# A change to a kernel

A Trainium2 kernel in Tile. Each change is traced through the code before it is run; then its result is given, and at the end why.

## The inputs

The reference program's inputs, by name, type and shape:

~~~text
L0_attn_x: float32 [32, 256, 128]
L0_attn_Wq: float32 [128, 128]
L0_attn_bq: float32 [128]
L0_attn_Wk: float32 [128, 128]
L0_attn_bk: float32 [128]
L0_attn_Wv: float32 [128, 128]
L0_attn_bv: float32 [128]
L0_attn_Wo: float32 [128, 128]
L0_attn_bo: float32 [128]
L0_ffn_w1_w: float32 [512, 128]
L0_ffn_w1_s: float32 [512]
L0_ffn_w2_w: float32 [512, 128]
L0_ffn_w2_s: float32 [512]
L0_ffn_h1_w: float32 [512, 512]
L0_ffn_h1_s: float32 [512]
L0_ffn_h2_w: float32 [512, 512]
L0_ffn_h2_s: float32 [512]
L0_ffn_w3_w: float32 [128, 512]
L0_ffn_w3_s: float32 [128]
~~~

## The kernel

This version passes the check below.

~~~python
from contextlib import ExitStack
import concourse.bass as bass
import concourse.tile as tile
from concourse import mybir
from concourse.masks import make_identity
from concourse._compat import with_exitstack
F32 = mybir.dt.float32
F32R = mybir.dt.float32r
BF16 = mybir.dt.bfloat16
I32 = mybir.dt.int32
AF = mybir.ActivationFunctionType
ALU = mybir.AluOpType
AX = mybir.AxisListType
PSUM = bass.MemoryType.PSUM
P = 128
B, T, D = 32, 256, 128
H, HD = 16, 8
W = 8
PAIRING, ROWS1, ROWS2 = 2, 62, 64
G, C = 4, 4
LEAD = 3
VHEAD = HD + 1
VSLOT = 3 * VHEAD
VCOLS = H // 2 * VSLOT + 32 + VHEAD - VSLOT
HID = 512
KC = HID // P
NPAIR = B // 2
TOK = 2 * T
NT = TOK // P
BIG = -(2.0**100)
EPS = 1e-5
class InOrder:
    def __init__(self, tc, engine):
        self.tc, self.engine = tc, engine
    def __getattr__(self, name):
        call = getattr(self.engine, name)
        return lambda *args, **kw: self.tc.keep_in_program_order(call(*args, **kw))
@with_exitstack
def tile_attn_ffn(
    ctx: ExitStack,
    tc: tile.TileContext,
    x: bass.AP,
    wqT: bass.AP,
    wkT: bass.AP,
    wvT: bass.AP,
    woT: bass.AP,
    bq: bass.AP,
    bk: bass.AP,
    bv: bass.AP,
    bo: bass.AP,
    w1T: bass.AP,
    w2T: bass.AP,
    h1T: bass.AP,
    h2T: bass.AP,
    w3T: bass.AP,
    s1: bass.AP,
    s2: bass.AP,
    sh1: bass.AP,
    sh2: bass.AP,
    s3: bass.AP,
    out: bass.AP,
):
    nc = tc.nc
    pe, vec, act, sp = (InOrder(tc, e) for e in (nc.tensor, nc.vector, nc.scalar, nc.sync))
    const = ctx.enter_context(tc.tile_pool(name="const", bufs=1))
    xv = x.rearrange("(n t p) d -> n p t d", t=NT, p=P)
    ov = out.rearrange("(n t p) d -> n p t d", t=NT, p=P)
    enter = ctx.enter_context
    xin = [const.tile([P, NT, D], F32, name=f"x{i}") for i in range(4)]
    x1s = [const.tile([P, NT, D], F32, name=f"x1_{i}") for i in range(3)]
    stats = enter(tc.tile_pool(name="stats", bufs=3))
    xtp = enter(tc.tile_pool(name="xtp", bufs=1))
    hlp = enter(tc.tile_pool(name="hlp", bufs=1))
    mp = enter(tc.tile_pool(name="mp", bufs=2))
    def load_x(n):
        t = xin[n % 4]
        sp.dma_start(out=t, in_=xv[n])
        return t
    xs = {0: load_x(0)}
    qs = [const.tile([P, W, TOK], F32R, name=f"qs{i}") for i in range(2)]
    ks = [const.tile([P, W, TOK], F32R, name=f"ks{i}") for i in range(2)]
    vec.memset(qs[0].bitcast(F32), 0.0)
    ident = const.tile([P, P], F32, name="ident")
    make_identity(nc, ident)
    half = const.tile([P, NT], F32, name="half")
    nc.gpsimd.memset(half, -0.5)
    nc.gpsimd.memset(ks[0].bitcast(F32), 0.0)
    ident_b = const.tile([P, P], BF16, name="ident_b")
    nothing = const.tile([P, 1], F32, name="nothing")
    wq_sb = const.tile([P, D], F32, name="wq_sb")
    wk_sb = const.tile([P, D], F32, name="wk_sb")
    bq_sb = const.tile([P, 1], F32, name="bq_sb")
    bk_sb = const.tile([P, 1], F32, name="bk_sb")
    wv_sb = const.tile([P, D], F32, name="wv_sb")
    bv_sb = const.tile([P, D], F32, name="bv_sb")
    wo_sb = const.tile([P, D], F32, name="wo_sb")
    bo_sb = const.tile([P, D], F32, name="bo_sb")
    tri_q = const.tile([P, P], BF16, name="tri_q")
    sctx = ctx.enter_context(ExitStack())
    setup = sctx.enter_context(tc.tile_pool(name="setup", bufs=1))
    raws = []
    for src, w_bias, bias, nm, eng in (
        (wqT, bq_sb, bq, "q", act), (wkT, bk_sb, bk, "k", sp),
    ):
        raw = setup.tile([P, D], F32, name=f"raw{nm}")
        eng.dma_start(out=raw, in_=src)
        raws.append(raw)
        for p in range(2):
            eng.dma_start(
                out=w_bias[64 * p : 64 * p + 64, :],
                in_=bias.rearrange("(f p) d e -> p d e f", p=2)[p],
            )
    def prepare(func):
        act.activation(nothing, half[:, 0:1], func)
    prepare(AF.Identity)
    act.dma_start(out=wv_sb, in_=wvT)
    act.dma_start(out=bv_sb, in_=bv.to_broadcast([P, D]))
    act.dma_start(out=bo_sb, in_=bo.to_broadcast([P, D]))
    for a in range(G):
        act.dma_start(
            out=wo_sb[C * HD * a : C * HD * (a + 1), :],
            in_=woT[:, :, a, :].rearrange("c d o -> (c d) o"),
        )
    for raw, dst in zip(raws, (wq_sb, wk_sb)):
        vec.tensor_copy(
            dst.rearrange("i (p d g) -> i p d g", p=2, g=W),
            raw.rearrange("i (g p d) -> i p d g", p=2, g=W),
        )
    vec.tensor_scalar(wq_sb, wq_sb, HD**-0.5, None, ALU.mult)
    vec.tensor_scalar(bq_sb, bq_sb, HD**-0.5, None, ALU.mult)
    def constants(step, one, value, lo, hi, nm):
        t = setup.tile([4, TOK], F32, name=nm)
        nc.gpsimd.iota(
            t, pattern=[[0, 2], [step, T]], base=0, channel_multiplier=0,
            allow_small_or_imprecise_dtypes=True,
        )
        nc.gpsimd.affine_select(
            out=t, in_=t, pattern=[[0, TOK]], base=1, channel_multiplier=-1,
            compare_op=ALU.is_ge, fill=0.0,
        )
        nc.gpsimd.affine_select(
            out=t, in_=t, pattern=[[0, TOK]], base=-one, channel_multiplier=1,
            compare_op=ALU.not_equal, fill=1.0,
        )
        u = setup.tile([4, TOK], F32, name=nm + "_mask")
        nc.gpsimd.memset(u, value)
        nc.gpsimd.affine_select(
            out=u, in_=u, pattern=[[0, 2], [1, T]], base=2 * P - lo, channel_multiplier=-P,
            compare_op=ALU.is_ge, fill=0.0,
        )
        nc.gpsimd.affine_select(
            out=u, in_=u, pattern=[[0, 2], [-1, T]], base=hi - 2 * P, channel_multiplier=P,
            compare_op=ALU.is_ge, fill=0.0,
        )
        nc.gpsimd.tensor_tensor(t, t, u, ALU.add)
        return t
    ones = setup.tile([2, TOK], F32, name="ones")
    nc.gpsimd.memset(ones, 1.0)
    const_rows = {
        "q": constants(-1, 0, 1.0, 0, 63, "qconst"),
        "k": constants(1, 1, BIG, 64, 127, "kconst"),
    }
    def stack_rows(dst, r, rows, eng):
        for p in range(2):
            eng.dma_start(
                out=dst.bitcast(F32)[64 * p + r : 64 * p + r + 2, :, :],
                in_=rows.unsqueeze(1).to_broadcast([2, W, TOK]),
            )
    def stack_constants(dst, nm, eng):
        for e in range(2):
            stack_rows(dst, W * e, const_rows[nm][2 * e : 2 * e + 2, :], eng)
    make_identity(nc, ident_b)
    nc.gpsimd.memset(tri_q, 0.0)
    nc.gpsimd.affine_select(
        out=tri_q, in_=tri_q, pattern=[[-1, P]], base=0, channel_multiplier=1,
        compare_op=ALU.is_ge, fill=BIG,
    )
    vaug = []
    for i in range(2):
        t = const.tile([P, NT, VCOLS], F32, name=f"vaug{i}")
        nc.gpsimd.memset(t, 0.0)
        for e in range(2):
            at = 2 * e * VHEAD + HD
            nc.gpsimd.memset(t[:, :, at : H // 2 * VSLOT : VSLOT], 1.0)
        vaug.append(t)
    layers = (
        ("w1", w1T, 1, HID), ("w2", w2T, 1, HID), ("h1", h1T, KC, HID), ("h2", h2T, KC, HID),
        ("w3", w3T, KC, D),
    )
    near = {
        nm: const.tile([P, k, o], F32R, name=f"{nm}_near") for nm, _, k, o in layers
    }
    sc = {}
    for nm in ("s1", "s2", "sh1", "sh2"):
        sc[nm] = const.tile([P, KC], F32, name=nm)
    sc["s3"] = const.tile([P, 1], F32, name="s3")
    def load_layers(pool):
        got = {}
        for nm, src, k, o in layers:
            got[nm] = pool.tile([P, k, o], F32, name=f"{nm}_sb")
            sp.dma_start(out=got[nm], in_=src.rearrange("(k p) o -> p k o", p=P))
        return got
    def load_scales():
        for dst, src in (
            (sc["s1"], s1), (sc["s2"], s2), (sc["sh1"], sh1), (sc["sh2"], sh2),
            (sc["s3"], s3.rearrange("o d -> d o")),
        ):
            sp.dma_start(out=dst, in_=src)
    def layernorm(y, dst, nm):
        st = stats.tile([P, NT, 6], F32, name=f"st{nm}", tag="st")
        mv = stats.tile([P, NT, 2], F32, name=f"mv{nm}", tag="mv")
        rs = stats.tile([P, NT], F32, name=f"rs{nm}", tag="rs")
        for t in range(NT):
            vec.bn_stats(st[:, t, :], y[:, t, :])
        for t in range(NT):
            vec.bn_aggr(mv[:, t, :], st[:, t, :])
        vec.tensor_scalar(rs, mv[:, :, 1], EPS, None, ALU.add)
        nc.gpsimd.tensor_tensor(rs, rs, half, ALU.pow)
        yield
        for t in range(NT):
            vec.tensor_scalar(
                dst[:, t, :], y[:, t, :], mv[:, t, 0:1], rs[:, t : t + 1], ALU.subtract, ALU.mult
            )
    ps_s = enter(tc.tile_pool(name="ps_s", bufs=3, space=PSUM))
    ps_w = enter(tc.tile_pool(name="ps_w", bufs=2, space=PSUM))
    def work(nm):
        return ps_w.tile([P, 512], F32, name=nm, tag="work")
    def two(nm):
        return ps_s.tile([P, 2, 512], F32, name=nm, tag="s")
    pairs = {}
    def halves(n, ps, bias, nm):
        pool = setup if n == 1 else hlp
        hi = pool.tile([P, TOK], F32R, name=f"{nm}hi_{n}", tag=f"{nm}hi")
        act.activation(hi, ps, AF.Identity, bias=bias)
        lo = pool.tile([P, TOK], F32R, name=f"{nm}lo_{n}", tag=f"{nm}lo")
        vec.scalar_tensor_tensor(
            lo, ps, bias, hi.bitcast(F32), ALU.add, ALU.subtract
        )
        return hi, lo
    def stack(n, nm, eng=sp):
        for r, part in {
            "q": ((0, 0), (1, 0), (2, 1), (3, 1)), "k": ((0, 0), (2, 0), (1, 1), (3, 1))
        }[nm]:
            eng.dma_start(
                out=pairs[n][nm][PAIRING + r :: W, :, :].bitcast(F32),
                in_=pairs[n][nm + "s"][part].bitcast(F32),
            )
    def project(n):
        xn = xs[n]
        if n + 1 < NPAIR:
            xs[n + 1] = load_x(n + 1)
        pt = work(f"pxT_{n}")
        for t in range(NT):
            pe.transpose(pt[:, t * P : (t + 1) * P], xn[:, t, :], ident)
        xT = xtp.tile([P, TOK], F32, name=f"xT_{n}", tag="xT", bufs=2)
        vec.tensor_copy(xT, pt)
        for t in range(NT):
            nc.gpsimd.tensor_tensor(xn[:, t, :], xn[:, t, :], bo_sb, ALU.add)
        yield
        pq = work(f"pq_{n}")
        pe.matmul(pq, lhsT=wq_sb, rhs=xT, start=True, stop=True)
        q = halves(n, pq, bq_sb, "q")
        yield
        pk = work(f"pk_{n}")
        pe.matmul(pk, lhsT=wk_sb, rhs=xT, start=True, stop=True)
        k = halves(n, pk, bk_sb, "k")
        m = mp.tile([P, 2, 2, H], F32, name=f"m_{n}", tag="m")
        pairs[n] = dict(
            q=qs[n % 2], k=ks[n % 2], qs=q, ks=k, m=m, xT=xT, xb=xs.pop(n)
        )
    def project_values(n):
        xT, v = pairs[n]["xT"], vaug[n % 2]
        pairs[n]["v"] = v
        pv = work(f"pv_{n}")
        for t in range(NT):
            pe.matmul(
                pv[:, t * D : (t + 1) * D], lhsT=xT[:, t * P : (t + 1) * P], rhs=wv_sb,
                start=True, stop=True,
            )
        to = v[:, :, 0 : H // 2 * VSLOT].rearrange("p t (r c k) -> p t r c k", r=2, c=C)
        src = pv.rearrange("p (t r e c d) -> p t r e c d", t=NT, r=2, e=2, c=C)
        bias = bv_sb.rearrange("p (r e c d) -> p r e c d", r=2, e=2, c=C)
        for r in range(2):
            for e in range(2):
                vec.tensor_tensor(
                    to[:, :, r, :, 2 * e * VHEAD : 2 * e * VHEAD + HD], src[:, :, r, e],
                    bias[:, r, e].unsqueeze(1).to_broadcast([P, NT, C, HD]), ALU.add,
                )
    def mask(s, p, first, count):
        rows = slice(64 * p, 64 * p + 64)
        for f in range(2):
            pe.matmul(
                s[64 * f : 64 * f + 64, :, first + 64 * f : first + 64 * f + 64],
                lhsT=ident_b[rows, rows],
                rhs=tri_q[rows, rows].unsqueeze(1).to_broadcast([64, count, 64]),
                start=False, stop=True, tile_position=(64 * p, 64 * f),
            )
    def row_maxima(n, i):
        q, k, m = (pairs[n][w] for w in "qkm")
        mv = m.rearrange("i b c (p g) -> i p g b c", p=2)
        a, part = divmod(i, 3)
        if part < 2:
            g = 2 * a + part
            s = two(f"s1_{n}_{g}").rearrange("i p (b j) -> i p b j", b=2)
            for b in range(2):
                for p in range(2):
                    rows = slice(64 * p, 64 * p + ROWS1)
                    pe.matmul(
                        s[:, p, b, :], lhsT=q[rows, g, b * T + P : (b + 1) * T],
                        rhs=k[rows, g, b * T : (b + 1) * T], start=(b == 0), stop=False,
                    )
            for p in range(2):
                mask(s[:, p], p, P, 2)
            vec.tensor_reduce(mv[:, :, g, :, 1], s, AX.X, ALU.max, negate=True)
            return
        s = two(f"s1_{n}_{a}d").rearrange("i p (h b j) -> i p h b j", h=2, b=2)
        for h in range(2):
            for b in range(2):
                for p in range(2):
                    rows = slice(64 * p, 64 * p + ROWS1)
                    i0 = b * T
                    pe.matmul(
                        s[:, p, h, b, :], lhsT=q[rows, 2 * a + h, i0 : i0 + P],
                        rhs=k[rows, 2 * a + h, i0 : i0 + P],
                        start=(h == 0 and b == 0), stop=False,
                    )
        for p in range(2):
            mask(s[:, p].rearrange("i h b j -> i (h b) j"), p, 0, 4)
        vec.tensor_reduce(
            mv[:, :, 2 * a : 2 * a + 2, :, 0], s, AX.X, ALU.max, negate=True
        )
    def maxima_to_rows(n):
        q, m = pairs[n]["q"], pairs[n]["m"]
        pm = work(f"pm_{n}")
        for t in range(NT):
            pe.transpose(pm[0:H, t * P : (t + 1) * P], m[:, t // 2, t % 2, :], ident)
        hi = mp.tile([H, TOK], F32R, name=f"mhi_{n}", tag="mhi", bufs=1)
        act.copy(hi, pm[0:H, :])
        lo = mp.tile([H, TOK], F32R, name=f"mlo_{n}", tag="mlo", bufs=1)
        vec.tensor_tensor(lo, pm[0:H, :], hi.bitcast(F32), ALU.subtract)
        for p in range(2):
            for r, part in enumerate((hi, lo)):
                at = 64 * p + ROWS1 + r
                sp.dma_start(
                    out=q[at : at + 1, :, :].bitcast(F32),
                    in_=part[W * p : W * (p + 1), :].bitcast(F32),
                )
    def weigh(n, i):
        q, k = (pairs[n][w] for w in "qk")
        a, part = divmod(i, 3)
        es = pairs[n].setdefault(("e", a), [])
        if part < 2:
            g = 2 * a + part
            s = two(f"s2_{n}_{g}").rearrange("j p (b i) -> j p b i", b=2)
            for b in range(2):
                for p in range(2):
                    rows = slice(64 * p, 64 * p + ROWS2)
                    pe.matmul(
                        s[:, p, b, :], lhsT=k[rows, g, b * T : b * T + P],
                        rhs=q[rows, g, b * T : (b + 1) * T], start=(b == 0), stop=(b == 1),
                    )
            e = ep.tile([P, 2, 2, T], F32, name=f"e_{n}_{g}", tag="e")
            on_diagonal = e[:, :, :, 0:P].rearrange("j p b i -> j (p b) i")
        else:
            s = two(f"s2_{n}_{a}d").rearrange("j p (h b i) -> j p h b i", h=2, b=2)
            for h in range(2):
                for b in range(2):
                    for p in range(2):
                        rows = slice(64 * p, 64 * p + ROWS2)
                        j0 = b * T + P
                        pe.matmul(
                            s[:, p, h, b, :], lhsT=k[rows, 2 * a + h, j0 : j0 + P],
                            rhs=q[rows, 2 * a + h, j0 : j0 + P],
                            start=(h == 0 and b == 0), stop=(h == 1 and b == 1),
                        )
            e = ep.tile([P, 2, 2, 2, P], F32, name=f"e_{n}_{a}d", tag="e")
            on_diagonal = e.rearrange("j p h b i -> j (p h b) i")
        act.activation(e, s, AF.Exp)
        nc.gpsimd.affine_select(
            out=on_diagonal, in_=on_diagonal, pattern=[[0, on_diagonal.shape[1]], [1, P]],
            base=0, channel_multiplier=-1, compare_op=ALU.is_ge, fill=0.0,
        )
        es.append(e)
    def outputs(n, a):
        v = pairs[n]["v"]
        *first, second = pairs[n][("e", a)]
        r, e = divmod(a, 2)
        if e == 0:
            pairs[n]["pa"] = work(f"pa_{n}_{r}").rearrange("c (b i) -> c b i", b=2)
        pa = pairs[n]["pa"]
        for jc in range(2):
            for b in range(2):
                for c in range(C):
                    h, p = c // 2, c % 2
                    at = VSLOT * (C * r + c) + VHEAD * e
                    pe.matmul(
                        pa[32 * c : 32 * (c + 1), b, jc * P :],
                        lhsT=v[:, 2 * b + jc, at : at + 32],
                        rhs=second[:, p, h, b, :] if jc else first[h][:, p, b, :],
                        start=(e == b == jc == 0), stop=(e == b == jc == 1),
                        tile_position=(0, 32 * c),
                    )
            if jc == 0:
                yield
        if e == 0:
            return
        oT = op.tile([P, TOK], F32, name=f"oT_{n}_{r}", tag="oT", bufs=1)
        act.copy(oT, pa.rearrange("c b i -> c (b i)"))
        yield
        if r == 0:
            pairs[n]["on"] = op.tile([P, NT, D], F32, name=f"on_{n}", tag="on", bufs=1)
        on = pairs[n]["on"].rearrange("i t (r e c d) -> i t r e c d", r=2, e=2, c=C)
        po = work(f"pt_{n}_{r}").rearrange("i (t c k) -> i t c k", t=NT, c=C)
        for t in range(NT):
            pe.transpose(po[:, t].rearrange("i c k -> i (c k)"), oT[:, t * P : (t + 1) * P], ident)
        rec = mp.tile([P, NT, C, 2], F32, name=f"rec_{n}_{r}", tag="rec")
        vec.reciprocal(rec, po[:, :, :, HD : HD + VHEAD + 1 : VHEAD])
        for e in range(2):
            vec.tensor_tensor(
                on[:, :, r, e], po[:, :, :, VHEAD * e : VHEAD * e + HD],
                rec[:, :, :, e : e + 1].to_broadcast([P, NT, C, HD]), ALU.mult,
            )
    def finish(n):
        on = pairs[n]["on"]
        pt = work(f"pon_{n}")
        for t in range(NT):
            pe.transpose(pt[:, t * P : (t + 1) * P], on[:, t, :], ident)
        onT = op.tile([P, TOK], F32, name=f"onT_{n}", tag="onT", bufs=1)
        vec.tensor_copy(onT, pt)
        yield
        po = work(f"po_{n}")
        for t in range(NT):
            pe.matmul(
                po[:, t * D : (t + 1) * D], lhsT=onT[:, t * P : (t + 1) * P], rhs=wo_sb,
                start=True, stop=True,
            )
        y = pairs[n]["xb"]
        vec.tensor_tensor(y, po.rearrange("p (t d) -> p t d", d=D), y, ALU.add)
    def first_norm(n):
        x1 = x1s[n % 3]
        yield from layernorm(pairs[n]["xb"], x1, f"a_{n}")
        pairs[n] = dict(x1=x1)
    def turn(n, exact):
        pt = work(f"px1T_{n}")
        for t in range(NT):
            pe.transpose(pt[:, t * P : (t + 1) * P], pairs[n]["x1"][:, t, :], ident)
        x1T = xtp.tile([P, 2, TOK], F32R, name=f"x1T_{n}", tag="x1T")
        if exact:
            act.copy(x1T[:, 0, :], pt)
            vec.tensor_tensor(x1T[:, 1, :], pt, x1T[:, 0, :].bitcast(F32), ALU.subtract)
        else:
            x1T = x1T.bitcast(F32)
            vec.tensor_copy(x1T[:, 0, :], pt)
        pairs[n]["x1T"] = x1T
    def product(ps, w, parts, start, stop):
        for i, part in enumerate(parts):
            pe.matmul(
                ps, lhsT=w, rhs=part, start=start and i == 0,
                stop=stop and i == len(parts) - 1,
            )
    def feed(n, exact, ws, hp, gp):
        final = n == NPAIR - 1
        even, odd = ("odd", "even") if final else ("even", "odd")
        x1T = pairs[n]["x1T"]
        parts = range(2 if exact else 1)
        kind = F32R if exact else F32
        h = hp.tile([P, len(parts), KC, TOK], kind, name=f"h0_{n}", tag=even)
        for o in range(KC):
            cols = slice(o * P, (o + 1) * P)
            pab = two(f"pw_{n}_{o}")
            pa, pb = pab[:, 0, :], pab[:, 1, :]
            product(pa, ws["w1"][:, 0, cols], [x1T[:, i, :] for i in parts], True, True)
            product(pb, ws["w2"][:, 0, cols], [x1T[:, i, :] for i in parts], True, True)
            sg = gp.tile([P, TOK], F32, name=f"sg_{n}_{o}", tag="sg")
            act.activation(sg, pa, AF.Silu, scale=sc["s1"][:, o : o + 1])
            whole = gp.tile([P, TOK], F32, name=f"h0w_{n}_{o}", tag="whole") if exact else h[:, 0, o, :]
            vec.scalar_tensor_tensor(
                whole, pb, sc["s2"][:, o : o + 1], sg, ALU.mult, ALU.mult
            )
            if exact:
                vec.tensor_copy(h[:, 0, o, :], whole)
                (nc.gpsimd if o < (1 if final else 2) else vec).tensor_tensor(
                    h[:, 1, o, :], whole, h[:, 0, o, :].bitcast(F32), ALU.subtract
                )
            yield
        prepare(AF.Gelu)
        for w, s, nm, tag in (
            (ws["h1"], sc["sh1"], "odd", odd), (ws["h2"], sc["sh2"], "even", even)
        ):
            got = hp.tile([P, len(parts), KC, TOK], kind, name=f"h{nm}_{n}", tag=tag)
            for os in ((0, 1), (2,), (3,)):
                both = two(f"p{nm}_{n}_{os[0]}")
                ph = {o: both[:, o - os[0], :] for o in os}
                for ks in ((0, 1, 2), (3,)):
                    for o in os:
                        for k in ks:
                            product(
                                ph[o], w[:, k, o * P : (o + 1) * P],
                                [h[:, i, k, :] for i in parts], k == 0, k == KC - 1,
                            )
                for o in os:
                    yield
                    if not exact:
                        act.activation(got[:, 0, o, :], ph[o], AF.Gelu, scale=s[:, o : o + 1])
                        continue
                    whole = gp.tile([P, TOK], F32, name=f"{nm}w_{n}_{o}", tag="whole")
                    hi, lo = (got[:, i, o, :] for i in range(2))
                    hasty = nm == "even" and o == KC - 1
                    if not hasty:
                        act.activation(hi, ph[o], AF.Gelu, scale=s[:, o : o + 1])
                    act.activation(whole, ph[o], AF.Gelu, scale=s[:, o : o + 1])
                    if hasty:
                        vec.tensor_copy(hi, whole)
                    vec.tensor_tensor(lo, whole, hi.bitcast(F32), ALU.subtract)
            h = got
        if n < NPAIR - 2:
            prepare(AF.Exp)
        elif not final:
            prepare(AF.Silu)
        pairs[n]["h"] = h
    def inexact_weights():
        found = const.tile([P, 11], F32, name="found")
        at = 0
        for nm, *_ in layers:
            rows = [t[nm].rearrange("p k o -> p (k o)") for t in (loaded, near)]
            for c in range(0, rows[0].shape[1], HID):
                whole, part = (t[:, c : c + HID] for t in rows)
                act.copy(part, whole)
                differ = once.tile([P, HID], F32, name=f"differ_{at}", tag="differ")
                vec.scalar_tensor_tensor(
                    differ, whole, 1.0, part.bitcast(F32), ALU.mult, ALU.not_equal,
                    accum_out=found[:, at : at + 1],
                )
                at += 1
                yield
        ones_col = const.tile([P, 1], F32, name="ones_col")
        nc.gpsimd.memset(ones_col, 1.0)
        count = work("pcount")
        pe.matmul(count[0:1, 0:11], lhsT=ones_col, rhs=found, start=True, stop=True)
        total = const.tile([1, 1], F32, name="total")
        vec.tensor_reduce(total, count[0:1, 0:11], AX.X, ALU.add)
        number = const.tile([1, 1], I32, name="number")
        vec.tensor_copy(number, total)
        pairs["inexact"] = number
    def last(n, exact, ws, gp):
        h = pairs[n]["h"]
        pT = work(f"pw3_{n}")
        for k in range(KC):
            parts = [h[:, i, k, :] for i in range(2 if exact else 1)]
            product(pT, ws["w3"][:, k, :], parts, k == 0, k == KC - 1)
        yT = gp.tile([P, TOK], F32, name=f"yT_{n}", tag="sg")
        act.activation(yT, pT, AF.Copy, scale=sc["s3"])
        yield
        po = work(f"py_{n}").rearrange("p (t d) -> p t d", d=D)
        for t in range(NT):
            pe.transpose(po[:, t, :], yT[:, t * P : (t + 1) * P], ident)
        y = yp.tile([P, NT, D], F32, name=f"y2_{n}", tag="y")
        vec.tensor_tensor(y, po, pairs[n]["x1"], ALU.add)
        z = yp.tile([P, NT, D], F32, name=f"z_{n}", tag="z")
        yield
        yield from layernorm(y, z, f"f_{n}")
        sp.dma_start(out=ov[n], in_=z)
        del pairs[n]
    def run(gen):
        for _ in gen:
            pass
    for n in range(2):
        run(project(n))
        if n:
            vec.memset(qs[n].bitcast(F32), 0.0)
            nc.gpsimd.memset(ks[n].bitcast(F32), 0.0)
        for nm, dst, eng in (("q", qs[n], sp), ("k", ks[n], act)):
            stack(n, nm, eng)
            stack_constants(dst, nm, eng)
        project_values(n)
        stack_rows(ks[n], ROWS1, ones, act)
    sctx.close()
    ep = enter(tc.tile_pool(name="ep", bufs=5))
    op = enter(tc.tile_pool(name="op", bufs=2))
    yp = enter(tc.tile_pool(name="yp", bufs=2))
    lctx = ctx.enter_context(ExitStack())
    once = lctx.enter_context(tc.tile_pool(name="once", bufs=1))
    for i in range(3 * G):
        row_maxima(0, i)
    maxima_to_rows(0)
    loaded = load_layers(once)
    load_scales()
    for i in range(LEAD):
        row_maxima(1, i)
    def step(n, exact=None, ws=None, hp=None, gp=None):
        side = iter(())
        settling = (
            last(n - 2, exact, ws, gp) if n > 1 else first_norm(0) if n else inexact_weights()
        )
        ahead = project(n + 2) if n + 2 < NPAIR else iter(())
        for i in range(3 * G):
            weigh(n, i)
            j = i if n else i + LEAD
            if n + 1 < NPAIR and j < 3 * G:
                row_maxima(n + 1, j)
            next(side, None)
            if n and i == 9:
                turn(n - 1, exact)
            if i in (0, 2, 4, 6) if n else i:
                next(settling, None)
            if i in ((3, 4, 5) if n == 1 else (1, 3, 5)):
                next(ahead, None)
            if i % 3 == 2:
                run(side)
                side = outputs(n, i // 3)
        run(settling)
        run(ahead)
        if n + 2 < NPAIR:
            stack(n + 2, "q")
            stack(n + 2, "k")
        def rest():
            yield from side
            yield
            if n + 1 < NPAIR:
                maxima_to_rows(n + 1)
                yield
            last_steps = finish(n)
            next(last_steps)
            yield
            if n + 2 < NPAIR:
                project_values(n + 2)
                yield
            yield from last_steps
            if n:
                yield
                yield from first_norm(n)
            if n == NPAIR - 1:
                yield
                turn(n, exact)
        if n:
            prepare(AF.Silu)
        due = rest()
        for _ in feed(n - 1, exact, ws, hp, gp) if n else ():
            next(due, None)
        run(due)
    def others(exact, ws, hp, gp):
        for n in range(1, NPAIR):
            step(n, exact, ws, hp, gp)
        settling = last(NPAIR - 2, exact, ws, gp)
        for i, _ in enumerate(feed(NPAIR - 1, exact, ws, hp, gp)):
            if i in (3, 4, 8, 9):
                next(settling, None)
        run(last(NPAIR - 1, exact, ws, gp))
    step(0)
    inexact = nc.values_load(
        pairs.pop("inexact"), min_val=0, max_val=P * HID * 11,
        skip_runtime_bounds_check_because="it is only compared with zero",
    )
    lctx.close()
    kept = dict(xs), {n: dict(pair) for n, pair in pairs.items()}
    with tc.If(inexact == 0) as branch:
        with tc.tile_pool(name="hp", bufs=1) as hp, tc.tile_pool(name="gp", bufs=2) as gp:
            others(True, near, hp, gp)
    xs.update(kept[0])
    pairs.update(kept[1])
    with branch.Else():
        with (
            tc.tile_pool(name="ws", bufs=1) as wp, tc.tile_pool(name="hp", bufs=1) as hp,
            tc.tile_pool(name="gp", bufs=1) as gp,
        ):
            others(False, load_layers(wp), hp, gp)
def kernel(**inputs):
    import numpy as np
    import concourse.bacc as bacc
    from concourse.bass_utils import run_bass_kernel_spmd as run
    a = {k.split("_", 1)[1]: np.asarray(v) for k, v in inputs.items()}
    def heads(w):
        w = w.reshape(G, C, HD, *w.shape[1:])
        return w.transpose(1, 2, 0, *range(3, w.ndim))
    def scale(s):
        return s.reshape(KC, P).T
    ins = {
        "x": a["attn_x"].reshape(B * T, D),
        "wqT": a["attn_Wq"].T,
        "wkT": a["attn_Wk"].T,
        "wvT": a["attn_Wv"].T,
        "woT": heads(a["attn_Wo"].T),
        "bq": heads(a["attn_bq"]),
        "bk": heads(a["attn_bk"]),
        "bv": a["attn_bv"].reshape(1, D),
        "bo": a["attn_bo"].reshape(1, D),
        "w1T": a["ffn_w1_w"].T,
        "w2T": a["ffn_w2_w"].T,
        "h1T": a["ffn_h1_w"].T,
        "h2T": a["ffn_h2_w"].T,
        "w3T": a["ffn_w3_w"].T,
        "s1": scale(a["ffn_w1_s"]),
        "s2": scale(a["ffn_w2_s"]),
        "sh1": scale(a["ffn_h1_s"]),
        "sh2": scale(a["ffn_h2_s"]),
        "s3": a["ffn_w3_s"].reshape(1, D),
    }
    nc = bacc.Bacc("TRN2", target_bir_lowering=False, num_devices=1)
    arrays, args = {}, []
    for name, v in ins.items():
        v = np.ascontiguousarray(v)
        arrays[f"in_{name}_dram"] = v
        args.append(
            nc.dram_tensor(
                f"in_{name}_dram", v.shape, mybir.dt.from_np(v.dtype), kind="ExternalInput"
            ).ap()
        )
    args.append(nc.dram_tensor("out_dram", (B * T, D), F32, kind="ExternalOutput").ap())
    with tile.TileContext(nc) as tc:
        tile_attn_ffn(tc, *args)
    r = run(nc, [arrays], core_ids=[0])
    return r.results[0]["out_dram"].reshape(B, T, D)
~~~

## The check

Each version is built for the chip and then run in the instruction-level simulator with its race detector on. The run must end, and the outputs must be finite and agree with the reference within bounds. A version can fail by a data race, a semaphore race, a deadlock, NaN or inf, wrong values, a read of memory that it has not written, or a refusal by the build. The simulator fills memory that was never written with NaN and refuses most reads of bytes that still belong to an earlier tile. Tile gives a tile its slot at its first write; tiles of one tag take their slots in the order in which the code first writes them, while other ready work may be reordered; a deadlock over slots is found when the kernel is built.

## Change 1, to the kernel above

~~~diff
--- before.py
+++ after.py
@@ -18,7 +18,7 @@
 W = 8
 PAIRING, ROWS1, ROWS2 = 2, 62, 64
 G, C = 4, 4
-LEAD = 3
+LEAD, LAG = 2, 3
 VHEAD = HD + 1
 VSLOT = 3 * VHEAD
 VCOLS = H // 2 * VSLOT + 32 + VHEAD - VSLOT
@@ -79,12 +79,23 @@
     xs = {0: load_x(0)}
     qs = [const.tile([P, W, TOK], F32R, name=f"qs{i}") for i in range(2)]
     ks = [const.tile([P, W, TOK], F32R, name=f"ks{i}") for i in range(2)]
-    vec.memset(qs[0].bitcast(F32), 0.0)
+    sctx = ctx.enter_context(ExitStack())
+    setup = sctx.enter_context(tc.tile_pool(name="setup", bufs=1))
+    row = setup.tile([P, 1], F32, name="row")
+    for p in range(2):
+        nc.gpsimd.iota(
+            row[64 * p : 64 * p + 64, :], pattern=[[0, 1]], base=0, channel_multiplier=1,
+            allow_small_or_imprecise_dtypes=True,
+        )
+    half = const.tile([P, NT], F32, name="half")
+    nc.gpsimd.memset(half, -0.5)
+    number = setup.tile([P, TOK], F32, name="number_of")
+    nc.gpsimd.iota(
+        number, pattern=[[0, 2], [1, T]], base=0, channel_multiplier=0,
+        allow_small_or_imprecise_dtypes=True,
+    )
     ident = const.tile([P, P], F32, name="ident")
     make_identity(nc, ident)
-    half = const.tile([P, NT], F32, name="half")
-    nc.gpsimd.memset(half, -0.5)
-    nc.gpsimd.memset(ks[0].bitcast(F32), 0.0)
     ident_b = const.tile([P, P], BF16, name="ident_b")
     nothing = const.tile([P, 1], F32, name="nothing")
     wq_sb = const.tile([P, D], F32, name="wq_sb")
@@ -96,8 +107,6 @@
     wo_sb = const.tile([P, D], F32, name="wo_sb")
     bo_sb = const.tile([P, D], F32, name="bo_sb")
     tri_q = const.tile([P, P], BF16, name="tri_q")
-    sctx = ctx.enter_context(ExitStack())
-    setup = sctx.enter_context(tc.tile_pool(name="setup", bufs=1))
     raws = []
     for src, w_bias, bias, nm, eng in (
         (wqT, bq_sb, bq, "q", act), (wkT, bk_sb, bk, "k", sp),
@@ -114,61 +123,47 @@
         act.activation(nothing, half[:, 0:1], func)
     prepare(AF.Identity)
     act.dma_start(out=wv_sb, in_=wvT)
+    for raw, dst, scale in zip(raws, (wq_sb, wk_sb), (HD**-0.5, 1.0)):
+        act.activation(
+            dst.rearrange("i (p d g) -> i p d g", p=2, g=W),
+            raw.rearrange("i (g p d) -> i p d g", p=2, g=W), AF.Copy, scale=scale,
+        )
+    act.activation(bq_sb, bq_sb, AF.Copy, scale=HD**-0.5)
     act.dma_start(out=bv_sb, in_=bv.to_broadcast([P, D]))
     act.dma_start(out=bo_sb, in_=bo.to_broadcast([P, D]))
-    for a in range(G):
-        act.dma_start(
-            out=wo_sb[C * HD * a : C * HD * (a + 1), :],
-            in_=woT[:, :, a, :].rearrange("c d o -> (c d) o"),
-        )
-    for raw, dst in zip(raws, (wq_sb, wk_sb)):
-        vec.tensor_copy(
-            dst.rearrange("i (p d g) -> i p d g", p=2, g=W),
-            raw.rearrange("i (g p d) -> i p d g", p=2, g=W),
-        )
-    vec.tensor_scalar(wq_sb, wq_sb, HD**-0.5, None, ALU.mult)
-    vec.tensor_scalar(bq_sb, bq_sb, HD**-0.5, None, ALU.mult)
-    def constants(step, one, value, lo, hi, nm):
-        t = setup.tile([4, TOK], F32, name=nm)
-        nc.gpsimd.iota(
-            t, pattern=[[0, 2], [step, T]], base=0, channel_multiplier=0,
-            allow_small_or_imprecise_dtypes=True,
-        )
-        nc.gpsimd.affine_select(
-            out=t, in_=t, pattern=[[0, TOK]], base=1, channel_multiplier=-1,
-            compare_op=ALU.is_ge, fill=0.0,
-        )
-        nc.gpsimd.affine_select(
-            out=t, in_=t, pattern=[[0, TOK]], base=-one, channel_multiplier=1,
-            compare_op=ALU.not_equal, fill=1.0,
-        )
-        u = setup.tile([4, TOK], F32, name=nm + "_mask")
-        nc.gpsimd.memset(u, value)
-        nc.gpsimd.affine_select(
-            out=u, in_=u, pattern=[[0, 2], [1, T]], base=2 * P - lo, channel_multiplier=-P,
-            compare_op=ALU.is_ge, fill=0.0,
-        )
-        nc.gpsimd.affine_select(
-            out=u, in_=u, pattern=[[0, 2], [-1, T]], base=hi - 2 * P, channel_multiplier=P,
-            compare_op=ALU.is_ge, fill=0.0,
-        )
-        nc.gpsimd.tensor_tensor(t, t, u, ALU.add)
-        return t
-    ones = setup.tile([2, TOK], F32, name="ones")
-    nc.gpsimd.memset(ones, 1.0)
-    const_rows = {
-        "q": constants(-1, 0, 1.0, 0, 63, "qconst"),
-        "k": constants(1, 1, BIG, 64, 127, "kconst"),
-    }
-    def stack_rows(dst, r, rows, eng):
-        for p in range(2):
-            eng.dma_start(
-                out=dst.bitcast(F32)[64 * p + r : 64 * p + r + 2, :, :],
-                in_=rows.unsqueeze(1).to_broadcast([2, W, TOK]),
-            )
-    def stack_constants(dst, nm, eng):
-        for e in range(2):
-            stack_rows(dst, W * e, const_rows[nm][2 * e : 2 * e + 2, :], eng)
+    fills = {}
+    def constants(nm, col):
+        t = setup.tile([P, TOK], F32, name=f"{nm}const")
+        vec.tensor_scalar(t, number, col["lo"], col["value"], ALU.is_ge, ALU.mult)
+        vec.scalar_tensor_tensor(t, number, col["hi"], t, ALU.is_le, ALU.mult)
+        vec.scalar_tensor_tensor(t, number, col["slope"], t, ALU.mult, ALU.add)
+        fills[nm] = t, col["base"]
+    def fill(dst, nm, eng, groups=slice(0, W)):
+        t, base = fills[nm]
+        to = dst[:, groups, :]
+        t = t.unsqueeze(1).to_broadcast([P, groups.stop - groups.start, TOK])
+        if eng is act:
+            act.activation(to, t, AF.Identity, bias=base)
+        else:
+            eng.tensor_scalar(to, t, base, None, ALU.add)
+    def column(nm):
+        return setup.tile([P, 1], F32, name=f"col_{nm}")
+    q, k = (
+        {w: column(f"{nm}_{w}") for w in ("lo", "hi", "value", "slope", "base")} for nm in "qk"
+    )
+    vec.tensor_scalar(q["base"], row, 0.0, None, ALU.is_equal)
+    vec.tensor_scalar(q["slope"], row, 1.0, -1.0, ALU.is_equal, ALU.mult)
+    vec.tensor_scalar(q["value"], row, float(W), None, ALU.is_equal)
+    for col, at in ((k, 64), (q, 0)):
+        for w, first in (("lo", at), ("hi", at + 63)):
+            vec.tensor_scalar(col[w], row, float(P), float(first - W * P), ALU.mult, ALU.add)
+    vec.scalar_tensor_tensor(q["value"], row, float(W + 1), q["value"], ALU.is_equal, ALU.add)
+    vec.tensor_scalar(k["base"], row, float(ROWS1), None, ALU.is_ge)
+    vec.tensor_scalar(k["value"], q["value"], BIG, None, ALU.mult)
+    vec.tensor_tensor(k["base"], k["base"], q["slope"], ALU.subtract)
+    k["slope"] = q["base"]
+    constants("k", k)
+    fill(ks[0], "k", act)
     make_identity(nc, ident_b)
     nc.gpsimd.memset(tri_q, 0.0)
     nc.gpsimd.affine_select(
@@ -297,7 +292,7 @@
             )
     def row_maxima(n, i):
         q, k, m = (pairs[n][w] for w in "qkm")
-        mv = m.rearrange("i b c (p g) -> i p g b c", p=2)
+        mv = m.rearrange("i b c (e p g) -> i e p g b c", e=2, p=2)[:, i // 6]
         a, part = divmod(i, 3)
         if part < 2:
             g = 2 * a + part
@@ -311,7 +306,7 @@
                     )
             for p in range(2):
                 mask(s[:, p], p, P, 2)
-            vec.tensor_reduce(mv[:, :, g, :, 1], s, AX.X, ALU.max, negate=True)
+            vec.tensor_reduce(mv[:, :, g % C, :, 1], s, AX.X, ALU.max, negate=True)
             return
         s = two(f"s1_{n}_{a}d").rearrange("i p (h b j) -> i p h b j", h=2, b=2)
         for h in range(2):
@@ -327,23 +322,28 @@
         for p in range(2):
             mask(s[:, p].rearrange("i h b j -> i (h b) j"), p, 0, 4)
         vec.tensor_reduce(
-            mv[:, :, 2 * a : 2 * a + 2, :, 0], s, AX.X, ALU.max, negate=True
-        )
-    def maxima_to_rows(n):
+            mv[:, :, 2 * a % C : 2 * a % C + 2, :, 0], s, AX.X, ALU.max, negate=True
+        )
+    def maxima_to_rows(n, halves=(0, 1)):
         q, m = pairs[n]["q"], pairs[n]["m"]
-        pm = work(f"pm_{n}")
-        for t in range(NT):
-            pe.transpose(pm[0:H, t * P : (t + 1) * P], m[:, t // 2, t % 2, :], ident)
-        hi = mp.tile([H, TOK], F32R, name=f"mhi_{n}", tag="mhi", bufs=1)
-        act.copy(hi, pm[0:H, :])
-        lo = mp.tile([H, TOK], F32R, name=f"mlo_{n}", tag="mlo", bufs=1)
-        vec.tensor_tensor(lo, pm[0:H, :], hi.bitcast(F32), ALU.subtract)
-        for p in range(2):
+        pm = work(f"pm_{n}_{halves[0]}")
+        e0, rows = halves[0], W * len(halves)
+        for t in range(NT):
+            pe.transpose(
+                pm[0:rows, t * P : (t + 1) * P],
+                m[:, t // 2, t % 2, W * e0 : W * e0 + rows], ident,
+            )
+        hi = mp.tile([H, TOK], F32R, name=f"mhi_{n}_{e0}", tag="mhi", bufs=1)
+        act.copy(hi[0:rows, :], pm[0:rows, :])
+        lo = mp.tile([H, TOK], F32R, name=f"mlo_{n}_{e0}", tag="mlo", bufs=1)
+        vec.tensor_tensor(
+            lo[0:rows, :], pm[0:rows, :], hi[0:rows, :].bitcast(F32), ALU.subtract
+        )
+        for i, e in enumerate(halves):
             for r, part in enumerate((hi, lo)):
-                at = 64 * p + ROWS1 + r
                 sp.dma_start(
-                    out=q[at : at + 1, :, :].bitcast(F32),
-                    in_=part[W * p : W * (p + 1), :].bitcast(F32),
+                    out=q[ROWS1 + r :: 64, C * e : C * e + C, :].bitcast(F32),
+                    in_=part[W * i : W * i + W, :].bitcast(F32),
                 )
     def weigh(n, i):
         q, k = (pairs[n][w] for w in "qk")
@@ -564,26 +564,40 @@
     def run(gen):
         for _ in gen:
             pass
-    for n in range(2):
-        run(project(n))
-        if n:
-            vec.memset(qs[n].bitcast(F32), 0.0)
-            nc.gpsimd.memset(ks[n].bitcast(F32), 0.0)
-        for nm, dst, eng in (("q", qs[n], sp), ("k", ks[n], act)):
-            stack(n, nm, eng)
-            stack_constants(dst, nm, eng)
-        project_values(n)
-        stack_rows(ks[n], ROWS1, ones, act)
+    ahead = project(0)
+    next(ahead)
+    constants("q", q)
+    fill(qs[0], "q", vec)
+    run(ahead)
+    stack(0, "q", sp)
+    stack(0, "k", act)
+    fill(ks[1], "k", nc.gpsimd)
+    ahead = project(1)
+    next(ahead)
+    fill(qs[1], "q", vec)
+    run(ahead)
+    stack(1, "q", sp)
+    stack(1, "k", act)
+    project_values(0)
+    for a in range(G):
+        act.dma_start(
+            out=wo_sb[C * HD * a : C * HD * (a + 1), :],
+            in_=woT[:, :, a, :].rearrange("c d o -> (c d) o"),
+        )
     sctx.close()
     ep = enter(tc.tile_pool(name="ep", bufs=5))
     op = enter(tc.tile_pool(name="op", bufs=2))
     yp = enter(tc.tile_pool(name="yp", bufs=2))
     lctx = ctx.enter_context(ExitStack())
     once = lctx.enter_context(tc.tile_pool(name="once", bufs=1))
-    for i in range(3 * G):
+    for i in range(6):
         row_maxima(0, i)
-    maxima_to_rows(0)
+    project_values(1)
+    maxima_to_rows(0, (0,))
     loaded = load_layers(once)
+    for i in range(6, 3 * G):
+        row_maxima(0, i)
+    maxima_to_rows(0, (1,))
     load_scales()
     for i in range(LEAD):
         row_maxima(1, i)
@@ -595,28 +609,34 @@
         ahead = project(n + 2) if n + 2 < NPAIR else iter(())
         for i in range(3 * G):
             weigh(n, i)
-            j = i if n else i + LEAD
-            if n + 1 < NPAIR and j < 3 * G:
+            j = i + {0: LEAD, 1: -LAG}.get(n, 0)
+            if n + 1 < NPAIR and 0 <= j < 3 * G:
                 row_maxima(n + 1, j)
             next(side, None)
             if n and i == 9:
                 turn(n - 1, exact)
-            if i in (0, 2, 4, 6) if n else i:
+            if i in (0, 2, 4, 6) if n else i < 11:
                 next(settling, None)
             if i in ((3, 4, 5) if n == 1 else (1, 3, 5)):
                 next(ahead, None)
             if i % 3 == 2:
                 run(side)
                 side = outputs(n, i // 3)
+            if n == 0 and i == 3 * G - LEAD:
+                maxima_to_rows(1)
         run(settling)
         run(ahead)
         if n + 2 < NPAIR:
             stack(n + 2, "q")
-            stack(n + 2, "k")
+            stack(n + 2, "k", sp if n else act)
         def rest():
             yield from side
             yield
-            if n + 1 < NPAIR:
+            if n == 1:
+                for i in range(3 * G - LAG, 3 * G):
+                    row_maxima(2, i)
+                    yield
+            if 0 < n < NPAIR - 1:
                 maxima_to_rows(n + 1)
                 yield
             last_steps = finish(n)
~~~

### Trace

1. Hunks in order.
 - `LEAD, LAG = 2, 3`: a loop offset.
 - `setup` opens earlier and gains `row` [P,1] and `number` [P,TOK]. The memsets of `qs[0]` and `ks[0]` go, and `half` moves.
 - The weight permutation and query scaling move from `vec` to `act`; the `wo_sb` loads move later.
 - `constants`, `ones`, `stack_rows` and `stack_constants` are replaced by ten columns, two [P,TOK] tiles and `fill`.
 - `row_maxima` orders columns of `m` as (e p g); `maxima_to_rows` takes `halves` and writes `q[ROWS1 + r :: 64, ...]`.
 - The prologue is written out by hand. `step` changes `j`, the settling condition, the place of `maxima_to_rows(1)`, the engine of one stack, and `rest`.

2. Do the new fills give the old rows? The two iotas with `channel_multiplier=1` write `row` = 0..63 on each half. The old query rows were: row 0 = 1, row 1 = -j, row 8 = 1 on j 0..63, row 9 = 1 on j 128..191. New: `q["base"]` is row==0, `q["slope"]` is -(row==1), `q["value"]` is row==8 plus row==9. `lo` = 128·row + 0 - 1024 gives 0 at row 8 and 128 at row 9; `hi` gives 63 and 191. These are equal.

3. Keys were: row 0 = j, row 1 = 1, row 8 = BIG on 64..127, row 9 = BIG on 192..255, rows 62 and 63 = 1. New: `k["slope"] = q["base"]` gives j on row 0. `k["base"]` is (row>=62) minus `q["slope"]`, so 1 on rows 62, 63 and 1. `lo` is 64 and 192, `hi` 127 and 255. These are equal, and all values are exact in the rounded type (integers to 255 and a power of two).

4. Is every row of `qs` and `ks` written? `fill` covers all 128 partitions with `groups=slice(0, W)`. `stack` then overwrites 2..5 modulo 8; rows 6 and 7 modulo 8 stay zero in q. Query rows 62 and 63 are zero until the maxima arrive, and `ROWS1` = 62 excludes them from the first scores. `ks[0]` is filled by `act` before `stack(0, "k", act)`; `qs[0]` by `vec` before `stack(0, "q", sp)`; `ks[1]` by GpSimd and `qs[1]` by `vec` before the stacks of pair 1. The same tile is named each time, so Tile adds the waits.

5. Who writes each column before its read? `q["value"]` is completed by the `W + 1` line before `k["value"]` multiplies it. `lo` and `hi` of both are set in the loop before `constants("k", k)`. The tile allocated as `col_k_slope` is replaced in the dict and never written, but it is also never read, so it asks for no slot at a first write.

6. Operand legality. `tensor_scalar(t, number, col["lo"], col["value"], ...)` has two pointer scalars, both F32, as the Trainium skill's VectorE page requires (the two must share a dtype). All start at partition 0, so no held-quadrant case arises. The `act` fill uses Identity with a [P,1] bias; the copies use Copy with an immediate scale. The GpSimd fill reads and writes SBUF only, so the PSUM ban is not met. Its F32R output matches GpSimd's existing write of `h[:, 1, o, :]`, also an F32R tile.

7. Names: does the new outer `number` collide with the one in `inexact_weights`? That function assigns its own local. The parameter `halves` hides the function only inside `maxima_to_rows`, which does not call it. The outer `q` and `k` are local again in the inner functions. Closed.

8. Space in `setup`: two raws 1 KiB, `number` and two constants 6 KiB, pair 1's halves 8 KiB, small columns. The old set was 1 + 8 + 2 + 8 KiB. It shrinks.

9. The maxima layout. For i = 0: a = 0, g = 0, `i // 6` = 0, columns 4p + 0. For i = 5: a = 1, diagonal, `2 * a % C` = 2, so g 2..3 with e = 0. For i = 11: a = 3, e = 1, g%4 = 2..3. Six calls therefore fill columns 0..7 for every b and c, and the next six 8..15. `maxima_to_rows(0, (0,))` follows calls 0..5 and reads only columns 0..7; `(1,)` reads 8..15 into `pm[0:8]`, with `part[0:8]`.

10. Destination order: `q[ROWS1 + r :: 64, C * e : C * e + C, :]` has partitions 62+r and 126+r, then four groups. Source row 4p+g matches p outermost, g next; counts 2·4·512 = 8·512. The partition stepping lies in dim 0, as the DMA page demands. With both halves, i = 1 reads rows 8..15. Correct.

11. Loop counts. Before `step(0)` calls 0 and 1 of pair 1 run; in it j = i + 2 covers 2..11 at i = 0..9. `maxima_to_rows(1)` fires at i = 10, after the last. In `step(1)`, j = i - 3 covers 0..8 at i = 3..11; `rest` does 9, 10, 11 and then `maxima_to_rows(2)`. From n = 2, j = i. `0 < n < NPAIR - 1` skips only pair 1's repeat and the end. Settling at n = 0 gets i = 0..10, eleven advances as before, and `run(settling)` finishes it.

12. Slots of "work" (two). At i = 10 of `step(0)`, `pa_0_1` holds one slot, taken at i = 9; `pm_1_0` takes the other and is freed by `act.copy` and the `vec` subtraction, neither waiting on `pa_0_1`. `pcount` follows after that. In the prologue pxT_0, pq_0, pk_0, pxT_1 each wait for readers issued earlier on `act` and `vec`; `fill(qs[0], "q", vec)` stands after the copy of pxT_0 and depends on nothing of PE. No cycle.

13. Slots of "s" (three): `rest` of step 1 inserts `row_maxima` between the matmuls of `both` and its Gelu. At most two can come between, in the (0, 1) group, and each frees its slot through a `vec` reduce that precedes the layer's subtraction. No cycle.

14. Other lifetimes: `xT_2` needs `xT_0`'s slot, whose last reader `project_values(0)` is in the prologue; `project_values(1)` precedes `step(0)`. `wo_sb` is loaded before `finish(0)`. `stack(2, "k", act)` waits in the ACT queue for `weigh(0, 11)`'s matmuls, which need exponentials and other work, all issued earlier. `ep` takes bytes of `setup`; its tiles wait for stacks and fills issued earlier.

15. Weighing: no fault found. The riskiest access is the pair-2 score pass split across `step(1)` and `rest`, closed by `for i in range(3 * G - LAG, 3 * G): row_maxima(2, i)` standing before `maxima_to_rows(n + 1)`. The never-written `col_k_slope` and the GpSimd pointer-scalar fill leave a small doubt about the build. The forecast is a pass.

Verdict before the run: it passes the check (chance of passing: 86 in 100).

### Result

The version passed the check. It also gave the right result on a Trainium2 chip.

## Why change 1 passed

A near version read memory that it had not written, or went out of bounds:

~~~text
RuntimeError: Attempt to read data for sbuf tensor bo_sb_106 (id: 30) accessed memory that's uninitialized
~~~

From that version to this one:

~~~diff
--- before.py
+++ after.py
@@ -131,4 +131,5 @@
     act.activation(bq_sb, bq_sb, AF.Copy, scale=HD**-0.5)
     act.dma_start(out=bv_sb, in_=bv.to_broadcast([P, D]))
+    act.dma_start(out=bo_sb, in_=bo.to_broadcast([P, D]))
     fills = {}
     def constants(nm, col):
@@ -579,5 +580,4 @@
     stack(1, "k", act)
     project_values(0)
-    act.dma_start(out=bo_sb, in_=bo.to_broadcast([P, D]))
     for a in range(G):
         act.dma_start(
~~~

The easiest thing to break in this prologue was the first write of a constant that `project` reads.

Before its first `yield`, `project(n)` runs `nc.gpsimd.tensor_tensor(xn[:, t, :], xn[:, t, :], bo_sb, ALU.add)`. The first `next(ahead)` after `ahead = project(0)` therefore reads `bo_sb`. The line that keeps this right is `act.dma_start(out=bo_sb, in_=bo.to_broadcast([P, D]))`, which stays beside the `bv_sb` load, ahead of the whole prologue. The change defers only the `wo_sb` loads past `project_values(0)`; those are first read in `finish(0)`.

The near version put the `bo_sb` load after `project_values(0)` too, hence after both `project(0)` and `project(1)`. Its message names `bo_sb` as uninitialized. The printed code reads that tile only in `project`, most likely first for pair 0.

The rule, from the Tile description and confirmed by the message, is that dependencies follow the order in which the code writes the accesses. A later load cannot supply an earlier read; it is ordered after it.

The rest holds too: the columns reproduce the old constant rows, and each half of the maxima is complete before its `maxima_to_rows`.

The trace in hindsight. The forecast was right. Steps 2 to 4 and 9 to 11 carried it, and their numbers recount correctly. Step 14 asked the deciding kind of question for `wo_sb` but never for `bo_sb`, which the near version shows to be the exposed one. The passing version does not have that fault.

Step 12 is false where it says "pxT_0, pq_0, pk_0, pxT_1 each wait for readers": with two "work" slots, `pxT_0` and `pq_0` take free ones, and waiting starts at `pk_0`. Its conclusion of no cycle stands. Step 13 says too much of the two inserted calls: the reduce of `row_maxima(2, 10)` precedes both subtractions of the (0, 1) group, but that of `row_maxima(2, 11)` comes after the subtraction for `o` = 0 and precedes only the one for `o` = 1. There too the conclusion of no cycle stands.

The result settles step 15's doubts: the unwritten `col_k_slope` and the GpSimd fill with a pointer scalar both build and run.

To carry over. When a prologue is rewritten and loads are deferred, find each moved tile's first reader in program order, inside generators up to their first `yield` too, and check that the load stands before it.
